# A change to a kernel

A Trainium2 kernel in raw Bass. Each change is traced through the code before it is run; then its result is given, and at the end why.

## The inputs

From the reference program:

~~~python
kernel_name = 'mk_adj_preln_d1_adj_r2_1b1718'
_drawn_inputs = setup_inputs
def setup_inputs(seed: int=0):
    np.random.seed(seed)
    _w = jnp.asarray
    def _rec_inputs():
        import jax
        import jax.numpy as jnp
        _gk = jax.random.key(seed)
        x = -0.0001538 + 1 * jax.random.normal(jax.random.fold_in(_gk, 1), (128, 128, 384), jnp.float32)
        _a = jax.random.bernoulli(jax.random.fold_in(_gk, 2), 0.125, (128, 128, 128))
        _a = jnp.logical_or(_a, jnp.swapaxes(_a, -1, -2))
        _a = jnp.logical_or(_a, jnp.eye(128, dtype=bool))
        adj = _a
        return (x, adj)
    x, adj = _rec_inputs()
    def _L0_gnn_setup():
        import jax, jax.numpy as jnp
        import numpy as np
        B, S, H = (4, 1024, 384)
        NUM_HEADS = 6
        HEAD_SIZE = H // NUM_HEADS
        NEG = -9000000000000000.0
        def _heads(x):
            b, s, _ = x.shape
            return x.reshape(b, s, NUM_HEADS, HEAD_SIZE).transpose(0, 2, 1, 3)
        key = jax.random.key(seed)
        ks = jax.random.split(key, 10)
        seq_inputs = jax.random.normal(ks[0], (B, S, H), dtype=jnp.float32)
        gm = jax.random.randint(ks[1], (B, S, S), 0, 2) > 0
        graph_mask = gm | jnp.eye(S, dtype=bool)[None]
        sc = 1.0 / np.sqrt(H)
        Wq = jax.random.normal(ks[2], (H, H), dtype=jnp.float32) * sc
        bq = jnp.zeros((H,), dtype=jnp.float32)
        Wk = jax.random.normal(ks[3], (H, H), dtype=jnp.float32) * sc
        bk = jnp.zeros((H,), dtype=jnp.float32)
        Wv = jax.random.normal(ks[4], (H, H), dtype=jnp.float32) * sc
        bv = jnp.zeros((H,), dtype=jnp.float32)
        Wf = jax.random.normal(ks[5], (H, H), dtype=jnp.float32) * sc
        bf = jnp.zeros((H,), dtype=jnp.float32)
        return {'seq_inputs': seq_inputs, 'Wq': Wq, 'bq': bq, 'Wk': Wk, 'bk': bk, 'Wv': Wv, 'bv': bv, 'Wf': Wf, 'bf': bf, 'graph_mask': graph_mask}
    _L0_gnn_all = _L0_gnn_setup()
    _L0_gnn_in = {k: v for k, v in _L0_gnn_all.items() if k in ('Wq', 'bq', 'Wk', 'bk', 'Wv', 'bv', 'Wf', 'bf')}
    del _L0_gnn_all
    return {'x': x, 'adj': adj, 'L0_gnn_Wq': _L0_gnn_in['Wq'], 'L0_gnn_bq': _L0_gnn_in['bq'], 'L0_gnn_Wk': _L0_gnn_in['Wk'], 'L0_gnn_bk': _L0_gnn_in['bk'], 'L0_gnn_Wv': _L0_gnn_in['Wv'], 'L0_gnn_bv': _L0_gnn_in['bv'], 'L0_gnn_Wf': _L0_gnn_in['Wf'], 'L0_gnn_bf': _L0_gnn_in['bf']}
def setup_inputs(seed=0):
    import zlib
    import numpy as np
    out = dict(_drawn_inputs(seed))
    spreads = {'L0_gnn_bq': (0.0, 0.8),
     'L0_gnn_bk': (0.0, 0.8),
     'L0_gnn_bv': (0.0, 0.1),
     'L0_gnn_bf': (0.0, 0.1)}
    factors = {}
    for name, (base, spread) in spreads.items():
        noise = np.random.default_rng([zlib.crc32(name.encode()), seed]).standard_normal(out[name].shape)
        drawn = base * np.exp(spread * noise) if base else spread * noise
        out[name] = jnp.asarray(drawn.astype(out[name].dtype))
    for name, factor in factors.items():
        out[name] = (out[name] * factor).astype(out[name].dtype)
    return out
~~~

## The kernel

This version passes the check below. Lines that stand in the diff are not repeated here, as marked.

~~~python
from contextlib import ExitStack
import concourse.bass as bass
# ... lines 3 to 8 stand in the diff
AX = mybir.AxisListType
GRAPHS, NODES, FEAT = 128, 128, 384
HEADS, HEAD = 6, 64
PAIRS = HEADS // 2
KT = FEAT // 128
GROUP = 4
COLS = GROUP * NODES
TILES = 2 * PAIRS
RING = 2 * GROUP
NEG = -9000000000000000.0
# ... lines 19 to 25 stand in the diff
    with ctx:
        def sb(name, shape, dt=F32):
            return ctx.enter_context(nc.sbuf_tensor(name, shape, dt))
        def ps(name, shape):
            return ctx.enter_context(nc.psum_tensor(name, shape, F32))
        def sem(name):
            return ctx.enter_context(nc.semaphore(name))
        w_raw = {n: sb(f"w_raw_{n}", [128, KT, FEAT]) for n in "qkvf"}
        w_hi = {n: sb(f"w_hi_{n}", [128, KT, FEAT], F32R) for n in "qkvf"}
        w_lo = {n: sb(f"w_lo_{n}", [128, KT, FEAT], F32R) for n in "qkvf"}
        qk_bias = sb("qk_bias", [128, 2, PAIRS])
        bv_col = sb("bv_col", [128, KT])
# ... lines 38 to 43 stand in the diff
        x_in = sb("x_in", [128, RING, FEAT])
        x_bias = sb("x_bias", [128, RING, FEAT])
        adj_in = sb("adj_in", [128, 2, GROUP, NODES], U8)
        mask = sb("mask", [128, 2, NODES])
        stats = sb("stats", [128, 2, 6])
        moments = sb("moments", [128, 2, 2])
        rstd = sb("rstd", [128, 2, 2])
        shift = sb("shift", [128, 2, 2])
# ... lines 52 to 58 stand in the diff
        sums = sb("sums", [128, 2, HEADS])
        inv_sums = sb("inv_sums", [128, 2, HEADS])
        pt = sb("pt", [128, HEADS, NODES])
        ct_hi = sb("ct_hi", [128, PAIRS, NODES], F32R)
        ct_lo = sb("ct_lo", [128, PAIRS, NODES], F32R)
        y = sb("y", [128, 2, FEAT])
        ps_s = ps("ps_s", [128, 2, 512])
        ps_pt = ps("ps_pt", [128, 2, 512])
# ... lines 67 to 74 stand in the diff
        ob_ready = sem("ob_ready")
        x_loaded = [sem(f"x_loaded{r}") for r in range(RING)]
        adj_loaded = [sem(f"adj_loaded{p}") for p in range(2)]
        bn_done = sem("bn_done")
        moments_ready = sem("moments_ready")
        rstd_step = sem("rstd_step")
        norm_ready = sem("norm_ready")
        h_ready = sem("h_ready")
        ht_ps = sem("ht_ps")
# ... lines 84 to 89 stand in the diff
        mask_step = sem("mask_step")
        mask_ready = sem("mask_ready")
        scores_ps = sem("scores_ps")
        masked = sem("masked")
        max_ready = sem("max_ready")
        exp_done = sem("exp_done")
        inv_ready = sem("inv_ready")
        probs_ready = sem("probs_ready")
        pt_ps = sem("pt_ps")
        pt_ready = sem("pt_ready")
        ct_ps = sem("ct_ps")
        ct_hi_ready = sem("ct_hi_ready")
        ct_lo_ready = sem("ct_lo_ready")
        proj_ps = sem("proj_ps")
        xb_ready = sem("xb_ready")
        y_ready = sem("y_ready")
        stored = [sem(f"stored{i}") for i in range(2)]
        def valid(u):
            return not isinstance(u, int) or 0 <= u < GRAPHS
# ... lines 109 to 116 stand in the diff
                    slot(base + i, FIRST + i)
            for t in range(LOOP_END, GRAPHS + LATE):
                slot(t, t % RING)
        def turns(u, k, d):
            r = (k + d) % RING
            return 2 * (u - r) + 16
        def group_of(t, k):
            return (k % RING) // GROUP, k % GROUP
        def tiles_of(j):
            return ([0, 1], [2], [3, 4], [5])[j]
        x_rows = x.rearrange("g n f -> n g f")
        out_rows = out.rearrange("g n f -> n g f")
        adj_rows = adj.rearrange("g q k -> q g k")
# ... lines 130 to 143 stand in the diff
                    sp.dma_start(x_in[:, r, :], x_rows[:, bass.ds(u, 1), :].rearrange("n g f -> n (g f)")
                                 ).then_inc(x_loaded[r], 16)
                if k % GROUP == 1 and valid(t + 3):
                    if isinstance(t, int):
                        wait(sp, mask_ready, t - 1)
                    sp.dma_start(adj_in[:, ((k + 3) % RING) // GROUP, :, :], adj_rows[:, bass.ds(t + 3, GROUP), :]
                                 ).then_inc(adj_loaded[((k + 3) % RING) // GROUP], 16)
                if valid(t - LATE):
                    u, r = t - LATE, (k - LATE) % 2
                    wait(sp, y_ready, u + 1)
                    sp.dma_start(out_rows[:, bass.ds(u, 1), :].rearrange("n g f -> n (g f)"), y[:, r, :]
                                 ).then_inc(stored[r], 16)
            slots(sp, slot)
            for r in range(2):
                sp.wait_ge(stored[r], 16 * GRAPHS // 2)
        @block.tensor
        def _(pe):
            mm = nc.tensor.matmul
            def split_product(psum, parts_a, parts_b, inc):
                todo = [(a, b, i) for i in range(KT) for a, b in ((0, 0), (0, 1), (1, 0))]
# ... lines 164 to 176 stand in the diff
                    cols = slice(j * NODES, (j + 1) * NODES)
# ... lines 178 to 188 stand in the diff
                    wait(pe, pt_ready, t - 1)
                    for hd in range(HEADS):
                        bank, at = hd // PAIRS, hd % PAIRS
                        last = nc.tensor.transpose(ps_pt[:, bank, at * NODES:(at + 1) * NODES],
# ... lines 193 to 222 stand in the diff
                    wait(pe, pt_ready, t)
                    wait(pe, ht_lo_ready, min(t + 8, GRAPHS) if isinstance(t, int) else t + 8)
                    for pair in range(PAIRS):
                        for odd in range(2):
                            rows = slice(odd * HEAD, (odd + 1) * HEAD)
                            f = (2 * pair + odd) * HEAD
# ... lines 229 to 237 stand in the diff
                    wait(pe, ct_lo_ready, t)
                    if isinstance(t, int):
                        wait(pe, ht_lo_ready, u)
                    for i in range(KT):
                        last = nc.tensor.transpose(ps_t[:, i * 128:(i + 1) * 128],
                                                   h[:, (k + NORM) % 2, i * 128:(i + 1) * 128], ident[:, :])
                    last.then_inc(ht_ps, 1)
# ... lines 245 to 252 stand in the diff
            slots(pe, slot)
# ... lines 254 to 262 stand in the diff
                    wait(act, pt_ps, t)
                    wait(act, ct_ps, t - 1)
                    activation(pt[:, :, :].rearrange("p (b h) n -> p b (h n)", b=2), ps_pt[:, :, 0:PAIRS * NODES],
                               ACT.Copy).then_inc(pt_ready, 1)
                if valid(t + NORM):
                    u, r = t + NORM, (k + NORM) % RING
                    wait(act, norm_ready, u + 1)
                    wait(act, x_loaded[r], turns(u, k, NORM))
# ... lines 271 to 280 stand in the diff
                    activation(ct_hi[:, :, :].rearrange("p a n -> p (a n)"), ps_t[:, 0:FEAT],
                               ACT.Copy).then_inc(ct_hi_ready, 1)
                if valid(t):
                    b = k % 2
                    wait(act, max_ready, t + 1)
                    wait(act, inv_ready, t - 1)
                    for hd in range(HEADS):
# ... lines 288 to 293 stand in the diff
                    wait(act, ht_ps, u + 1)
                    if j == 0:
                        wait(act, qk_ps, 2 * (t + GROUP))
                        wait(act, v_ps, t + GROUP)
# ... lines 298 to 317 stand in the diff
                    u, r = t - LATE, (k - LATE) % RING
                    wait(dve, proj_ps, u + 1)
                    wait(dve, xb_ready, u + 1)
                    if not isinstance(t, int) or u >= 2:
                        wait(dve, stored[r % 2], 8 * (u - r % 2))
                    tt(y[:, r % 2, :], ps_r[:, 0:FEAT], x_bias[:, r, :], ALU.add).then_inc(y_ready, 1)
                if valid(t):
                    b = k % 2
                    wait(dve, scores_ps, t + 1)
                    wait(dve, mask_ready, t + 1)
                    wait(dve, pt_ps, t - 1)
# ... lines 329 to 335 stand in the diff
                    u, r = t + STATS, (k + STATS) % RING
                    wait(dve, x_loaded[r], turns(u, k, STATS))
                    nc.vector.bn_stats(stats[:, r % 2, :], x_in[:, r, :]).then_inc(bn_done, 1)
                    wait(dve, norm_ready, u - 1)
                    dve.wait_ge(bn_done, u + 1)
                if valid(t):
                    wait(dve, exp_done, t - 1)
                    dve.wait_ge(masked, 2 * t + 2)
                    nc.vector.tensor_reduce(neg_max[:, b, :], s[:, b, :, :], AX.X, ALU.max,
# ... lines 345 to 374 stand in the diff
                    at = slice(ju * NODES, (ju + 1) * NODES)
# ... lines 376 to 382 stand in the diff
            nc.gpsimd.memset(ones[:, :], 1.0).then_inc(pool_const, 1)
            nc.gpsimd.memset(minus_half[:, :], -0.5).then_inc(pool_const, 1)
            pool.wait_ge(pool_const, 3)
# ... lines 386 to 393 stand in the diff
                if valid(t + STATS):
                    wait(pool, moments_ready, t + STATS + 1)
                    wait(pool, h_ready, t + STATS - 1)
                if valid(t + 1):
                    pu, ju = group_of(t + 1, k + 1)
                    if ju == 0:
                        wait(pool, adj_loaded[pu], 2 * (t + 1 - pu * GROUP) + 16)
                    wait(pool, masked, 2 * t)
                if valid(t + XB):
                    r = (k + XB) % RING
                    nc.gpsimd.tensor_tensor(x_bias[:, r, :], x_in[:, r, :], out_bias[:, :], ALU.add
                                            ).then_inc(xb_ready, 1)
                if valid(t + STATS):
                    u, b = t + STATS, (k + STATS) % 2
                    nc.gpsimd.tensor_scalar(rstd[:, b, 0:1], moments[:, b, 1:2], EPS, None, ALU.add
                                            ).then_inc(rstd_step, 1)
                    nc.gpsimd.tensor_scalar(shift[:, b, 0:1], moments[:, b, 0:1], -1.0, None, ALU.mult
                                            ).then_inc(rstd_step, 1)
                if valid(t + 1):
                    nc.gpsimd.tensor_scalar(mask[:, (k + 1) % 2, :], adj_in[:, pu, ju, :], -NEG, NEG,
                                            ALU.mult, ALU.add).then_inc(mask_ready, 1)
                if valid(t + STATS):
                    pool.wait_ge(rstd_step, 3 * u + 2)
                    nc.gpsimd.tensor_tensor(rstd[:, b, 1:2], rstd[:, b, 0:1], minus_half[:, :], ALU.pow
                                            ).then_inc(rstd_step, 1)
                    pool.wait_ge(rstd_step, 3 * u + 3)
                    nc.gpsimd.tensor_tensor(shift[:, b, 1:2], shift[:, b, 0:1], rstd[:, b, 1:2], ALU.mult
                                            ).then_inc(norm_ready, 1)
                if valid(t):
                    b = k % 2
                    wait(pool, inv_ready, t + 1)
# ... lines 425 to 431 stand in the diff
    import concourse.bacc as _bacc
    from concourse import mybir as _mybir
    from concourse.bass_utils import run_bass_kernel_spmd as _run
    nc = _bacc.Bacc("TRN2", target_bir_lowering=False, num_devices=1)
    arrays, args = {}, []
    for name in _INS:
        a = _np.ascontiguousarray(inputs[name])
        arrays[f"in_{name}"] = a
        args.append(nc.dram_tensor(f"in_{name}", a.shape, _mybir.dt.from_np(a.dtype), kind="ExternalInput").ap())
    shape = inputs["x"].shape
    args.append(nc.dram_tensor("out_0", shape, _mybir.dt.float32, kind="ExternalOutput").ap())
    graph_attention(nc, *args)
    r = _run(nc, [arrays], core_ids=[0])
    return r.results[0]["out_0"]
~~~

## The check

Each version is built for the chip and then run in the instruction-level simulator with its race detector on. The run must end, and the outputs must be finite and agree with the reference within bounds. A version can fail by a data race, a semaphore race, a deadlock, NaN or inf, wrong values, a read of memory that it has not written, or a refusal by the build. The simulator fills memory that was never written with NaN and refuses most reads of bytes that still belong to an earlier tile. The race detector takes semaphore waits and drains, with what follows from them, as order. Queue order serves between TensorE's matmuls and transposes, except in the row-tile case below; on another engine it does not order a compute instruction's write after an earlier compute instruction's read, whatever the distance. It also counts as data races, when nothing orders them, two engines on one PSUM bank and 32-partition quadrant, reads included; two matmuls from different row tiles of one tiling mode into one bank and quadrant; and two Pool instructions in which different Q7 cores both read or both write the same 16 partitions, the cores being counted from each operand's start partition. A wait on an engine's compute instruction covers its earlier compute instructions. Most reads of SBUF or PSUM bytes last written under another tensor's name are refused, padding included.

## Change 1, to the kernel above

~~~diff
--- before.py
+++ after.py
@@ -3,6 +3,8 @@
 from concourse import mybir
 F32 = mybir.dt.float32
 F32R = mybir.dt.float32r
+F16 = mybir.dt.float16
+I32 = mybir.dt.int32
 U8 = mybir.dt.uint8
 ALU = mybir.AluOpType
 ACT = mybir.ActivationFunctionType
@@ -19,7 +21,10 @@
 EPS = 1e-5
 SCALE = 1.0 / HEAD ** 0.5
 LOAD, STATS, NORM, LATE = 12, 9, 8, 2
-XB = 6
+XB = 3
+EXPONENT = 0x7F800000
+TOP = 16.0
+TINY = 2.0 ** -100
 FIRST, LOOP_END = 4, 116
 def graph_attention(nc, x, adj, Wq, bq, Wk, bk, Wv, bv, Wf, bf, out):
     ctx = ExitStack()
@@ -38,6 +43,11 @@
         bv_wide = sb("bv_wide", [128, KT, 128])
         bf_row = sb("bf_row", [1, FEAT])
         out_bias = sb("out_bias", [128, FEAT])
+        largest = sb("largest", [128, 2, 3])
+        largest_all = sb("largest_all", [128, 2])
+        power = sb("power", [128, 2])
+        w_scale = sb("w_scale", [128, 2])
+        unscale = sb("unscale", [128, 3])
         ident = sb("ident", [128, 128])
         ones = sb("ones", [128, 128])
         minus_half = sb("minus_half", [128, 1])
@@ -52,7 +62,10 @@
         h = sb("h", [128, 2, FEAT])
         ht_hi = sb("ht_hi", [128, 2, KT, COLS], F32R)
         ht_lo = sb("ht_lo", [128, 2, KT, COLS], F32R)
-        qk = sb("qk", [128, 2, TILES, COLS])
+        q_st = sb("q_st", [128, 2, PAIRS, 2, COLS], F16)
+        k_hi = sb("k_hi", [128, 2, PAIRS, 2, COLS], F16)
+        k_lo = sb("k_lo", [128, 2, PAIRS, 2, COLS], F16)
+        q_low = sb("q_low", [128, 2, COLS], F16)
         v = sb("v", [128, 2, GROUP, FEAT])
         s = sb("s", [128, 2, HEADS, NODES])
         neg_max = sb("neg_max", [128, 2, HEADS])
@@ -67,8 +80,13 @@
         ps_qk = [ps(f"ps_qk{i}", [128, COLS]) for i in range(2)]
         ps_t = ps("ps_t", [128, 512])
         ps_r = ps("ps_r", [128, 512])
-        w_loaded = sem("w_loaded")
-        w_split = sem("w_split")
+        w_loaded = {n: sem(f"w_loaded_{n}") for n in "qkvf"}
+        b_loaded = sem("b_loaded")
+        w_hi_ready = sem("w_hi_ready")
+        w_lo_ready = sem("w_lo_ready")
+        scale_step = sem("scale_step")
+        largest_ready = sem("largest_ready")
+        scale_ready = sem("scale_ready")
         pool_const = sem("pool_const")
         bv_ready = sem("bv_ready")
         ob_ps = sem("ob_ps")
@@ -84,6 +102,9 @@
         ht_hi_ready = sem("ht_hi_ready")
         ht_lo_ready = sem("ht_lo_ready")
         qk_ps = sem("qk_ps")
+        qk_hi_ready = sem("qk_hi_ready")
+        qk_out = sem("qk_out")
+        odd_moved = sem("odd_moved")
         qk_ready = sem("qk_ready")
         v_ps = sem("v_ps")
         v_ready = sem("v_ready")
@@ -109,8 +130,10 @@
         def wait(eng, semaphore, value):
             if not isinstance(value, int) or value > 0:
                 eng.wait_ge(semaphore, value)
-        def slots(eng, slot):
+        def slots(eng, slot, weights=lambda: None):
             for t in range(-LOAD, FIRST):
+                if t == -GROUP:
+                    weights()
                 slot(t, t % RING)
             with eng.Fori(FIRST, LOOP_END - RING + 1, RING) as base:
                 for i in range(RING):
@@ -130,24 +153,31 @@
         block = ctx.enter_context(nc.Block())
         @block.sync
         def _(sp):
-            for n, w in zip("qkvf", (Wq, Wk, Wv, Wf)):
-                sp.dma_start(w_raw[n][:, :, :], w.rearrange("(k p) n -> p k n", p=128)).then_inc(w_loaded, 16)
-            with nc.allow_non_contiguous_dma(reason="three bias vectors, once"):
-                for i, b in enumerate((bq, bk)):
-                    sp.dma_start(qk_bias[:, i, :], b.rearrange("(k p) -> p k", p=128)).then_inc(w_loaded, 16)
-                sp.dma_start(bv_col[:, :], bv.rearrange("(k p) -> p k", p=128)).then_inc(w_loaded, 16)
-            sp.dma_start(bf_row[:, :], bf.rearrange("(a n) -> a n", a=1)).then_inc(w_loaded, 16)
+            def weights():
+                loads = {"v": Wv, "q": Wq, "k": Wk, "f": Wf}
+                for n, w in loads.items():
+                    sp.dma_start(w_raw[n][:, :, :], w.rearrange("(k p) n -> p k n", p=128)).then_inc(w_loaded[n], 16)
+                    if n == "v":
+                        with nc.allow_non_contiguous_dma(reason="three bias vectors, once"):
+                            for i, b in enumerate((bq, bk)):
+                                sp.dma_start(qk_bias[:, i, :], b.rearrange("(k p) -> p k", p=128)
+                                             ).then_inc(b_loaded, 16)
+                            sp.dma_start(bv_col[:, :], bv.rearrange("(k p) -> p k", p=128)).then_inc(b_loaded, 16)
+                        sp.dma_start(bf_row[:, :], bf.rearrange("(a n) -> a n", a=1)).then_inc(b_loaded, 16)
             def slot(t, k):
+                if isinstance(t, int) and t == 3 - LOAD:
+                    weights()
                 if valid(t + LOAD):
                     u, r = t + LOAD, (k + LOAD) % RING
                     wait(sp, xb_ready, u - RING + 1)
                     sp.dma_start(x_in[:, r, :], x_rows[:, bass.ds(u, 1), :].rearrange("n g f -> n (g f)")
                                  ).then_inc(x_loaded[r], 16)
-                if k % GROUP == 1 and valid(t + 3):
+                if k % GROUP == 0 and valid(t + GROUP):
+                    at = (k % RING) // GROUP ^ 1
                     if isinstance(t, int):
-                        wait(sp, mask_ready, t - 1)
-                    sp.dma_start(adj_in[:, ((k + 3) % RING) // GROUP, :, :], adj_rows[:, bass.ds(t + 3, GROUP), :]
-                                 ).then_inc(adj_loaded[((k + 3) % RING) // GROUP], 16)
+                        wait(sp, mask_ready, t)
+                    sp.dma_start(adj_in[:, at, :, :], adj_rows[:, bass.ds(t + GROUP, GROUP), :]
+                                 ).then_inc(adj_loaded[at], 16)
                 if valid(t - LATE):
                     u, r = t - LATE, (k - LATE) % 2
                     wait(sp, y_ready, u + 1)
@@ -164,13 +194,14 @@
                 for n, (a, b, i) in enumerate(todo):
                     last = mm(psum, parts_a[a](i), parts_b[b](i), start=n == 0, stop=n == len(todo) - 1)
                 last.then_inc(*inc)
-            pe.wait_ge(bv_ready, 1)
+            def output_bias():
+                pe.wait_ge(bv_ready, 1)
+                pe.wait_ge(w_loaded["f"], 16)
+                pe.wait_ge(b_loaded, 64)
+                for i in range(KT):
+                    mm(ps_s[:, 0, 0:FEAT], bv_wide[:, i, :], w_raw["f"][:, i, :], start=i == 0, stop=False)
+                mm(ps_s[:, 0, 0:FEAT], ones[0:1, :], bf_row[:, :], start=False, stop=True).then_inc(ob_ps, 1)
             pe.wait_ge(pool_const, 4)
-            for i in range(KT):
-                mm(ps_r[:, 0:FEAT], bv_wide[:, i, :], w_raw["f"][:, i, :], start=i == 0, stop=False)
-            mm(ps_r[:, 0:FEAT], ones[0:1, :], bf_row[:, :], start=False, stop=True).then_inc(ob_ps, 1)
-            pe.wait_ge(w_split, 8)
-            pe.wait_ge(ob_ready, 1)
             def slot(t, k):
                 p, j = group_of(t, k)
                 if valid(t):
@@ -178,11 +209,13 @@
                     if j == 0:
                         wait(pe, qk_ready, 2 * (t + GROUP))
                     wait(pe, masked, 2 * t)
+                    if isinstance(t, int) and t == 0:
+                        wait(pe, ob_ready, 1)
                     for pair in range(PAIRS):
                         for odd in range(2):
-                            rows = slice(odd * HEAD, (odd + 1) * HEAD)
-                            last = mm(ps_s[:, odd, pair * NODES:(pair + 1) * NODES], qk[rows, p, pair, cols],
-                                      qk[rows, p, PAIRS + pair, cols], start=True, stop=True)
+                            for part in (k_hi, k_lo):
+                                last = mm(ps_s[:, odd, pair * NODES:(pair + 1) * NODES], q_st[:, p, pair, odd, cols],
+                                          part[:, p, pair, odd, cols], start=part is k_hi, stop=part is k_lo)
                     last.then_inc(scores_ps, 1)
                 if valid(t - 1):
                     wait(pe, probs_ready, t)
@@ -193,30 +226,37 @@
                                                    s[:, (k - 1) % 2, hd, :], ident[:, :])
                     last.then_inc(pt_ps, 1)
                 g = t - j + GROUP
+                at_h = slice(j * NODES, (j + 1) * NODES)
+                tiles = tiles_of(j)
+                two = len(tiles) == 2
+                done = t + GROUP
                 def qk_tile(tile):
                     wn, pair = "qk"[tile // PAIRS], tile % PAIRS
                     at = slice(pair * 128, (pair + 1) * 128)
-                    n_slot = g - GROUP + j
-                    two = len(tiles_of(j)) == 2
-                    if two and tile == tiles_of(j)[1]:
-                        wait(pe, qk_ready, 2 * (n_slot + GROUP))
+                    if two and tile == tiles[0]:
+                        wait(pe, v_ready, done)
                     else:
-                        wait(pe, qk_ready, 2 * (n_slot + GROUP) - (1 if not two else 2))
+                        wait(pe, qk_out, 2 * done - (0 if two else 1))
                     split_product(ps_qk[tile % 2][:, :],
                                   [lambda i: w_hi[wn][:, i, at], lambda i: w_lo[wn][:, i, at]],
                                   [lambda i: ht_hi[:, 1 - p, i, :], lambda i: ht_lo[:, 1 - p, i, :]],
                                   (qk_ps, 1 if two else 2))
-                if valid(g):
-                    if j == 0:
-                        wait(pe, ht_hi_ready, g + GROUP)
-                        wait(pe, ht_lo_ready, g + GROUP)
+                def v_tile(psum):
+                    split_product(psum, [lambda i: ht_hi[:, 1 - p, i, at_h], lambda i: ht_lo[:, 1 - p, i, at_h]],
+                                  [lambda i: w_hi["v"][:, i, :], lambda i: w_lo["v"][:, i, :]], (v_ps, 1))
+                if valid(g) and j == 0:
+                    wait(pe, ht_hi_ready, g + GROUP)
+                    wait(pe, ht_lo_ready, g + GROUP)
+                if valid(g) and isinstance(t, int) and t == -GROUP:
+                    wait(pe, w_hi_ready, 1)
+                    wait(pe, w_lo_ready, 1)
+                if valid(g) and two:
                     wait(pe, y_ready, t - 1)
                     if isinstance(t, int):
-                        wait(pe, v_ready, t + GROUP)
-                    at = slice(j * NODES, (j + 1) * NODES)
-                    split_product(ps_r[:, 0:FEAT],
-                                  [lambda i: ht_hi[:, 1 - p, i, at], lambda i: ht_lo[:, 1 - p, i, at]],
-                                  [lambda i: w_hi["v"][:, i, :], lambda i: w_lo["v"][:, i, :]], (v_ps, 1))
+                        wait(pe, v_ready, done)
+                    v_tile(ps_r[:, 0:FEAT])
+                if valid(g) and not two:
+                    qk_tile(tiles[0])
                 if valid(t - 1):
                     pp, jj = group_of(t - 1, k - 1 + RING)
                     wait(pe, v_ready, t)
@@ -229,9 +269,20 @@
                             last = mm(ps_t[rows, pair * NODES:(pair + 1) * NODES], v[:, pp, jj, f:f + HEAD],
                                       pt[:, odd * PAIRS + pair, :], start=True, stop=True)
                     last.then_inc(ct_ps, 1)
-                if valid(g):
-                    for tile in tiles_of(j):
+                if valid(g) and isinstance(t, int) and t == -GROUP:
+                    wait(pe, w_hi_ready, 3)
+                    wait(pe, w_lo_ready, 3)
+                if valid(g) and two:
+                    for tile in tiles:
                         qk_tile(tile)
+                if valid(g) and not two:
+                    wait(pe, qk_out, 2 * done)
+                    v_tile(ps_qk[1 - tiles[0] % 2][:, 0:FEAT])
+                if isinstance(t, int) and t == -GROUP:
+                    output_bias()
+                if isinstance(t, int) and t == 0:
+                    wait(pe, w_hi_ready, 4)
+                    wait(pe, w_lo_ready, 4)
                 if valid(t + NORM):
                     u = t + NORM
                     wait(pe, h_ready, u + 1)
@@ -245,8 +296,9 @@
                 if valid(t - 1):
                     wait(pe, ct_hi_ready, t)
                     wait(pe, ct_lo_ready, t)
-                    wait(pe, v_ready, min(t + 5, GRAPHS) if isinstance(t, int) else t + 5)
-                    if isinstance(t, int):
+                    if two and valid(g):
+                        wait(pe, v_ready, t + GROUP + 1)
+                    else:
                         wait(pe, y_ready, t - 1)
                     split_product(ps_r[:, 0:FEAT], [lambda i: ct_hi[:, i, :], lambda i: ct_lo[:, i, :]],
                                   [lambda i: w_hi["f"][:, i, :], lambda i: w_lo["f"][:, i, :]], (proj_ps, 1))
@@ -254,9 +306,13 @@
         @block.scalar
         def _(act):
             activation = nc.scalar.activation
-            act.wait_ge(w_loaded, 16 * 8)
-            for n in "qkvf":
-                activation(w_hi[n][:, :, :], w_raw[n][:, :, :], ACT.Copy).then_inc(w_split, 1)
+            def weights():
+                for n in "vqkf":
+                    act.wait_ge(w_loaded[n], 16)
+                    if n in "qk":
+                        act.wait_ge(scale_ready, 1)
+                    scale = w_scale[:, "qk".index(n):"qk".index(n) + 1] if n in "qk" else 1.0
+                    activation(w_hi[n][:, :, :], w_raw[n][:, :, :], ACT.Copy, scale=scale).then_inc(w_hi_ready, 1)
             def slot(t, k):
                 p, j = group_of(t, k)
                 if valid(t - 1):
@@ -271,10 +327,25 @@
                     wait(act, ht_ps, u - 1)
                     activation(h[:, r % 2, :], x_in[:, r, :], ACT.Relu, bias=shift[:, r % 2, 1:2],
                                scale=rstd[:, r % 2, 1:2]).then_inc(h_ready, 1)
-                if valid(t + GROUP):
+                tiles = tiles_of(j)
+                two = len(tiles) == 2
+                def v_tile():
                     wait(act, v_ps, t + GROUP + 1)
                     wait(act, ct_ps, t - 3)
-                    activation(v[:, 1 - p, j, :], ps_r[:, 0:FEAT], ACT.Copy).then_inc(v_ready, 1)
+                    psum = ps_r if two else ps_qk[1 - tiles[0] % 2]
+                    activation(v[:, 1 - p, j, :], psum[:, 0:FEAT], ACT.Copy).then_inc(v_ready, 1)
+                def qk_tile(tile):
+                    which, pair = tile // PAIRS, tile % PAIRS
+                    count = 1 if two and tile == tiles[0] else 2
+                    wait(act, qk_ps, 2 * (t + GROUP) + count)
+                    if j == 0 and tile == 0:
+                        wait(act, scores_ps, t)
+                    activation((q_st, k_hi)[which][:, 1 - p, pair, 0, :], ps_qk[tile % 2][:, :], ACT.Identity,
+                               bias=qk_bias[:, which, pair:pair + 1]).then_inc(qk_hi_ready, 1 if two else 2)
+                if valid(t + GROUP) and two:
+                    v_tile()
+                if valid(t + GROUP) and not two:
+                    qk_tile(tiles[0])
                 if valid(t - 1):
                     wait(act, ct_ps, t)
                     wait(act, proj_ps, t - 1)
@@ -288,6 +359,11 @@
                         last = activation(s[:, b, hd, :], s[:, b, hd, :], ACT.Exp, bias=neg_max[:, b, hd:hd + 1],
                                           accum_out=sums[:, b, hd:hd + 1])
                     last.then_inc(exp_done, 1)
+                if valid(t + GROUP) and two:
+                    for tile in tiles:
+                        qk_tile(tile)
+                if valid(t + GROUP) and not two:
+                    v_tile()
                 if valid(t + NORM):
                     u = t + NORM
                     pu, ju = group_of(u, k + NORM)
@@ -298,20 +374,47 @@
                     activation(ht_hi[:, pu, :, ju * NODES:(ju + 1) * NODES],
                                ps_t[:, 0:FEAT].rearrange("p (k n) -> p k n", k=KT),
                                ACT.Copy).then_inc(ht_hi_ready, 1)
-            slots(act, slot)
+            slots(act, slot, weights)
         @block.vector
         def _(dve):
             tt = nc.vector.tensor_tensor
-            dve.wait_ge(w_loaded, 16 * 8)
-            nc.vector.tensor_copy(bv_wide[:, :, :], bv_col[:, :].unsqueeze(2).to_broadcast([128, KT, 128])
-                                  ).then_inc(bv_ready, 1)
-            for i, n in enumerate("qkvf"):
-                dve.wait_ge(w_split, i + 1)
-            for n in "qkvf":
-                dve.wait_ge(w_split, 4)
-                tt(w_lo[n][:, :, :], w_raw[n][:, :, :], w_hi[n][:, :, :].bitcast(F32), ALU.subtract).then_inc(w_split, 1)
-            dve.wait_ge(ob_ps, 1)
-            nc.vector.tensor_copy(out_bias[:, :], ps_r[:, 0:FEAT]).then_inc(ob_ready, 1)
+            scalar = nc.vector.tensor_scalar
+            copy = nc.vector.tensor_copy
+            def low_weights(names):
+                for n in names:
+                    dve.wait_ge(w_hi_ready, "vqkf".index(n) + 1)
+                    scale = w_scale[:, "qk".index(n):"qk".index(n) + 1] if n in "qk" else 1.0
+                    nc.vector.scalar_tensor_tensor(out=w_lo[n][:, :, :], in0=w_raw[n][:, :, :], scalar=scale,
+                                                   in1=w_hi[n][:, :, :].bitcast(F32), op0=ALU.mult, op1=ALU.subtract
+                                                   ).then_inc(w_lo_ready, 1)
+            def weights():
+                dve.wait_ge(b_loaded, 64)
+                copy(bv_wide[:, :, :], bv_col[:, :].unsqueeze(2).to_broadcast([128, KT, 128])).then_inc(bv_ready, 1)
+                for i, n in enumerate("qk"):
+                    dve.wait_ge(w_loaded[n], 16)
+                    nc.vector.tensor_reduce(largest[:, i, 0:1], w_raw[n][:, :, :], AX.XY, ALU.max,
+                                            apply_absolute_value=True).then_inc(scale_step, 1)
+                    nc.vector.tensor_reduce(largest[:, i, 1:2], qk_bias[:, i, :], AX.X, ALU.max,
+                                            apply_absolute_value=True).then_inc(scale_step, 1)
+                dve.wait_ge(scale_step, 4)
+                tt(largest[:, :, 2], largest[:, :, 0], largest[:, :, 1], ALU.max).then_inc(scale_step, 1)
+                low_weights("v")
+                dve.wait_ge(largest_ready, 1)
+                scalar(largest[:, :, 2], largest_all[:, :], TINY, None, ALU.max).then_inc(scale_step, 1)
+                dve.wait_ge(scale_step, 6)
+                scalar(power[:, :].bitcast(I32), largest[:, :, 2].bitcast(I32), EXPONENT, None, ALU.bitwise_and
+                       ).then_inc(scale_step, 1)
+                dve.wait_ge(scale_step, 7)
+                nc.vector.reciprocal(w_scale[:, :], power[:, :]).then_inc(scale_step, 1)
+                scalar(unscale[:, 0:2], power[:, :], 1.0 / TOP, None, ALU.mult).then_inc(scale_step, 1)
+                dve.wait_ge(scale_step, 9)
+                scalar(w_scale[:, :], w_scale[:, :], TOP, None, ALU.mult).then_inc(scale_step, 1)
+                scalar(unscale[:, 2:3], unscale[:, 0:1], unscale[:, 1:2], SCALE, ALU.mult, ALU.mult
+                       ).then_inc(scale_step, 1)
+                dve.wait_ge(scale_step, 11)
+                tt(qk_bias[:, :, :], qk_bias[:, :, :], w_scale[:, :].unsqueeze(2).to_broadcast([128, 2, PAIRS]),
+                   ALU.mult).then_inc(scale_ready, 1)
+                low_weights("qkf")
             def slot(t, k):
                 p, j = group_of(t, k)
                 if valid(t - LATE):
@@ -329,7 +432,8 @@
                     for odd in range(2):
                         nc.vector.scalar_tensor_tensor(
                             out=s[:, b, odd * PAIRS:(odd + 1) * PAIRS, :],
-                            in0=ps_s[:, odd, 0:PAIRS * NODES].rearrange("p (h n) -> p h n", h=PAIRS), scalar=SCALE,
+                            in0=ps_s[:, odd, 0:PAIRS * NODES].rearrange("p (h n) -> p h n", h=PAIRS),
+                            scalar=unscale[:, 2:3],
                             in1=mask[:, b:b + 1, :].to_broadcast([128, PAIRS, NODES]), op0=ALU.mult, op1=ALU.add,
                         ).then_inc(masked, 1)
                 if valid(t + STATS):
@@ -345,30 +449,58 @@
                                             negate=True).then_inc(max_ready, 1)
                 if valid(t + STATS):
                     nc.vector.bn_aggr(moments[:, r % 2, :], stats[:, r % 2, :]).then_inc(moments_ready, 1)
-                def qk_tile(tile):
+                tiles = tiles_of(j)
+                two = len(tiles) == 2
+                def count(tile):
+                    return 2 * (t + GROUP) + (1 if two and tile == tiles[0] else 2)
+                def qk_lower(tile):
                     which, pair = tile // PAIRS, tile % PAIRS
-                    two = len(tiles_of(j)) == 2
-                    n = 2 * (t + GROUP) + (1 if two and tile == tiles_of(j)[0] else 2)
-                    wait(dve, qk_ps, n)
-                    if j == 0 and tile == 0:
-                        wait(dve, scores_ps, t)
-                    nc.vector.tensor_scalar(qk[:, 1 - p, tile, :], ps_qk[tile % 2][:, :],
-                                            qk_bias[:, which, pair:pair + 1], None, ALU.add
-                                            ).then_inc(qk_ready, 1 if two else 2)
+                    wait(dve, qk_hi_ready, count(tile))
+                    upper = (q_st, k_hi)[which][:, 1 - p, pair, 0, :]
+                    lower = q_low[:, tile % 2, :] if which == 0 else k_lo[:, 1 - p, pair, 0, :]
+                    nc.vector.scalar_tensor_tensor(out=lower, in0=ps_qk[tile % 2][:, :],
+                                                   scalar=qk_bias[:, which, pair:pair + 1], in1=upper,
+                                                   op0=ALU.add, op1=ALU.subtract).then_inc(qk_out, 1 if two else 2)
+                def qk_stack(tile):
+                    which, pair = tile // PAIRS, tile % PAIRS
+                    top, bottom = slice(0, HEAD), slice(HEAD, 2 * HEAD)
+                    dve.wait_ge(qk_out, count(tile))
+                    inc = 1 if two else 2
+                    if which == 0:
+                        q = q_st[:, 1 - p, pair, :, :]
+                        copy(q[top, 1, :], q_low[bottom, tile % 2, :])
+                        copy(q[bottom, 1, :], q[bottom, 0, :]).then_inc(odd_moved, inc)
+                        dve.wait_ge(odd_moved, count(tile))
+                        copy(q[bottom, 0, :], q_low[top, tile % 2, :]).then_inc(qk_ready, inc)
+                    else:
+                        hi, lo = k_hi[:, 1 - p, pair, :, :], k_lo[:, 1 - p, pair, :, :]
+                        copy(hi[bottom, 1, :], hi[bottom, 0, :])
+                        copy(hi[top, 1, :], hi[bottom, 0, :])
+                        copy(lo[bottom, 1, :], lo[bottom, 0, :])
+                        copy(lo[top, 1, :], lo[bottom, 0, :]).then_inc(odd_moved, inc)
+                        dve.wait_ge(odd_moved, count(tile))
+                        copy(hi[bottom, 0, :], hi[top, 0, :])
+                        copy(lo[bottom, 0, :], lo[top, 0, :]).then_inc(qk_ready, inc)
+                if valid(t + GROUP) and not two:
+                    qk_lower(tiles[0])
                 if valid(t - 1):
                     wait(dve, ct_hi_ready, t)
                     tt(ct_lo[:, :, :].rearrange("p a n -> p (a n)"), ps_t[:, 0:FEAT],
                        ct_hi[:, :, :].rearrange("p a n -> p (a n)").bitcast(F32), ALU.subtract
                        ).then_inc(ct_lo_ready, 1)
-                if valid(t + GROUP):
-                    qk_tile(tiles_of(j)[0])
+                if valid(t + GROUP) and not two:
+                    qk_stack(tiles[0])
                 if valid(t):
                     wait(dve, exp_done, t + 1)
                     wait(dve, probs_ready, t - 1)
                     nc.vector.reciprocal(inv_sums[:, k % 2, :], sums[:, k % 2, :]).then_inc(inv_ready, 1)
-                if valid(t + GROUP):
-                    for tile in tiles_of(j)[1:]:
-                        qk_tile(tile)
+                if valid(t + GROUP) and two:
+                    for tile in tiles:
+                        qk_lower(tile)
+                        qk_stack(tile)
+                if isinstance(t, int) and t == -GROUP:
+                    dve.wait_ge(ob_ps, 1)
+                    copy(out_bias[:, :], ps_s[:, 0, 0:FEAT]).then_inc(ob_ready, 1)
                 if valid(t + NORM):
                     u = t + NORM
                     pu, ju = group_of(u, k + NORM)
@@ -376,7 +508,7 @@
                     wait(dve, ht_hi_ready, u + 1)
                     tt(ht_lo[:, pu, :, at], ps_t[:, 0:FEAT].rearrange("p (k n) -> p k n", k=KT),
                        ht_hi[:, pu, :, at].bitcast(F32), ALU.subtract).then_inc(ht_lo_ready, 1)
-            slots(dve, slot)
+            slots(dve, slot, weights)
         @block.gpsimd
         def _(pool):
             nc.gpsimd.memset(ident[:, :], 0.0).then_inc(pool_const, 1)
@@ -386,8 +518,14 @@
             nc.gpsimd.affine_select(out=ident[:, :], in_=ident[:, :], compare_op=ALU.not_equal, fill=1.0, base=0,
                                     pattern=[[-1, 128]], channel_multiplier=1).then_inc(pool_const, 1)
             pool.wait_ge(pool_const, 4)
-            pool.wait_ge(ob_ready, 1)
+            RMAX = bass.bass_isa.ReduceOp.max
+            def weights():
+                pool.wait_ge(scale_step, 5)
+                nc.gpsimd.partition_all_reduce(largest_all[:, :], largest[:, :, 2], 128, RMAX
+                                               ).then_inc(largest_ready, 1)
             def slot(t, k):
+                if isinstance(t, int) and t == -XB:
+                    pool.wait_ge(ob_ready, 1)
                 if valid(t + XB):
                     wait(pool, h_ready, t + XB + 1)
                     wait(pool, y_ready, t - 1)
@@ -425,7 +563,7 @@
                     nc.gpsimd.tensor_tensor(s[:, b, :, :], s[:, b, :, :],
                                             inv_sums[:, b, :].unsqueeze(2).to_broadcast([128, HEADS, NODES]),
                                             ALU.mult).then_inc(probs_ready, 1)
-            slots(pool, slot)
+            slots(pool, slot, weights)
 _INS = ["x", "adj"] + [f"L0_gnn_{n}" for n in ("Wq", "bq", "Wk", "bk", "Wv", "bv", "Wf", "bf")]
 def kernel(**inputs):
     import numpy as _np
~~~

### Trace

1. Hunks in order.
- F16, I32; `XB` 6→3; `EXPONENT`, `TOP`, `TINY`.
- New tiles `largest`, `largest_all`, `power`, `w_scale`, `unscale`.
- `qk` (fp32) replaced by fp16 `q_st`, `k_hi`, `k_lo`, `q_low`.
- Semaphores: `w_loaded[n]`, `b_loaded`, `w_hi_ready`, `w_lo_ready`, `scale_*`, `largest_ready`, `qk_hi_ready`, `qk_out`, `odd_moved`.
- `slots` calls `weights()` at t=-4.
- SP: weights at t=-9; adj load moved to k%4==0.
- PE: `output_bias` into `ps_s` bank 0; K=128 fp16 scores; V tile in `ps_r` (j=0,2) or the spare `ps_qk` (j=1,3); projection wait changed.
- ACT: scaled `w_hi`; evacuates upper q/k and V.
- DVE: scale chain, `qk_lower`, `qk_stack`, `out_bias` copy.
- Pool: `partition_all_reduce`; `ob_ready` wait at t=-3.

2. Do x loads deadlock with `XB=3`? SP at slot t loads u=t+12 after `xb_ready >= t+5`. Pool produces x_bias(t+4) in slot t+1, after `h_ready >= t+5`, `y_ready >= t`, and at t+1=-3 `ob_ready`. DVE first needs x(t+12) in slot t+3. SP is blocked before storing y(t-2); DVE waits for that store for y(t), in slot t+2. Pool slot t+1 also waits `moments_ready >= t+11` (DVE slot t+1), `masked >= 2t+2` (DVE slot t) and `h_ready >= t+9` (ACT slot t). All precede DVE slot t+2. First case: t=-4 needs `xb_ready` 1 from Pool slot -3, needing x(6) stats; x(0..7) are loaded by t=-5. No cycle. x_in reuse: stats(u-8) precede h(u-8), which precedes x_bias(u-8).

3. Adj. t=-4 loads graphs 0..3 into `at`=0 (k=4); t=0 loads 4..7 into 1. Inside the loop there is no `mask_ready` wait. Slot t overwrites graphs t-4..t-1, whose masks Pool read by slot t-2. SP has just waited `xb_ready >= t+5`, from Pool slot t+1, and a wait covers earlier instructions. For t=116,120 `wait(sp, mask_ready, t)` covers. Count: graph 8, pu=0 needs 32, the second load. It agrees.

4. Prologue chain. DVE at -4: reduces (1..4), max (5), Pool all-reduce, ACT `w_hi` v, `low_weights("v")`, then 6, 7, 8–9, 10–11, `scale_ready`. Each step has its wait. The rewrite of `largest[:, :, 2]` follows `largest_ready`, which covers Pool's read and transitively step 5. In-place `w_scale` waits 9. `qk_bias` is rewritten after 11, above the reduce reads. ACT waits `scale_ready` before q, k and therefore before any bias use. PE waits `w_hi_ready`/`w_lo_ready` 1, 3, 4 in the order v,q,k,f, matching both producers. `ob_ps` comes late in PE slot -4, after tiles 0,1, whose waits are `v_ready` 0 and `qk_out` 0. `scores` at t=0 wait `ob_ready` before overwriting `ps_s`. Closed.

5. Counters: each slot adds 2 to `qk_ps`, `qk_hi_ready`, `qk_out`, `odd_moved`, `qk_ready`; after slot t the value is 2(t+5). Waits at odd values: in a one-tile slot (j=1, done=t+4), `qk_out >= 2*done-1` refers to the previous two-tile slot, which increments by 1s. For t=-3: value 1, tile 0 lower done, bank `ps_qk[0]` free for tile 2. Reachable. For j=3: tile 5 uses bank 1; previous tiles are 3 (bank 1, first) and 4. `2*done-1` marks tile 3. Right bank. V then goes to bank 1-(tile%2) after `qk_out >= 2*done`: j=1 bank 1 after tile 1; j=3 bank 0 after tile 4. Both agree.

6. Two-tile slots. j=2: tile 3 into bank 1, last holding V of j=1, waits `v_ready >= done`, the count after slot t-1. Tile 4 into bank 0 waits `qk_out >= 2*done`, tile 2 read. j=0: tile 0 bank 0 held V of j=3; tile 1 bank 1 held tile 5. Same waits. ACT versus DVE on one bank: DVE reads after `qk_hi_ready`; ACT's next read follows a PE write ordered after `qk_out`. No overlap.

7. `ps_r`. In a two-tile slot, V write waits `y_ready >= t-1`, the read of proj(t-2); projection waits `v_ready >= t+5`. In a one-tile slot the projection waits `y_ready >= t-1`. Last slots (t≥124, g=128 invalid) take the `else`. Cycle test at t=1: PE projection waits ct_hi/ct_lo; ACT order is pt, h, tile upper, ct_hi; PE order is scores, transposes, tile, ct. DVE: mask, lower, ct_lo. Consistent. At j=0 ACT's exp precedes uppers; DVE's `ht_lo` at slot end waits `ht_hi`, last on ACT. PE's `ht_lo_ready >= t+8` comes from slot t-1. No cycle.

8. SBUF reuse. `q_st[1-p]` tile 0 upper waits `scores_ps >= t`; later ACT writes follow it. DVE writes follow `qk_hi_ready`, transitively after that wait. `q_low[:, tile%2]`: tile 2 (slot j=1) overwrites slot 0, read by tile 0's copies, the last being `copy(q[bottom, 0, :], q_low[top, ...])`. Between them tile 1's `dve.wait_ge(qk_out, ...)` waits on a later DVE instruction, covering those reads. Next group's tile 0 and 1 are far behind many such waits. In `qk_stack`, the overwrite of `q[bottom,0]` waits `odd_moved`, covering its reader and, through `qk_out`, the `in1=upper` read. For k, `odd_moved` on the fourth copy covers the three before it. This is the riskiest access and it is closed.

9. Values. Head even: q stack = [hi_even; lo_even], k = [k_even; k_even]; odd slot: [lo_odd; hi_odd] against [k_odd; k_odd]. Two matmuls (k_hi `start`, k_lo `stop`) give (hi+lo)·(k_hi+k_lo). Each pair's group closes before the next `start` clears the bank's bits, and the Trainium skill, PSUM — Partial Sum Buffer, states that only bits are cleared, data stays. All bytes of `q_st`, `k_hi`, `k_lo` are written. Scaling: weights and bias times 16/power, max below 32. Power is about 2 (bias max ≈2.5); q about 8×, far from 65504. `unscale[2]` = power_q·power_k/256·SCALE undoes it. Scaling by powers of two keeps `w_lo` exact.

10. Legality. PSUM stays at 8 banks. SBUF: fp16 3×2×3×2×512×2 = 36864 plus 2048, against 24576 removed; growth 14336 B. Total: weights 55296, x rings 24576, ht 24576, v 12288, qk 38912, s 6144, rest about 22000: near 184 KB, below 208 KiB. Copies shift 64 partitions with one input each, so the two-input quadrant rule does not apply; `qk_lower` has one PSUM input and starts at partition 0. `unscale[:,0:1]`, `unscale[:,1:2]` share fp32. On `partition_all_reduce`, the bitwise op on an I32 view, and the Q7 core rule for that instruction, the Trainium skill does not say; its Pool neighbours touch other tiles.

11. No fault was found in printed lines. Remaining risk lies in the builder's treatment of `partition_all_reduce`, the bitwise scalar and fp16 outputs. The riskiest access, overwriting `q[bottom, 0, :]`, is closed by `dve.wait_ge(odd_moved, count(tile))`. The version is expected to pass.

Verdict before the run: it passes the check (chance of passing: 66 in 100).

### Result

The version passed the check.

## Why change 1 passed

A near version failed with a data race:

~~~text
RaceCondition: Single-core race (core 0)
WRITE(q_st) without proper synchronization with prior op READ(q_st) which is DVE instruction #35, but this WRITE is only synchronized with DVE instructions through #34.
Prior Instruction I-2912 : DVE TensorCopy wait:S[qk_out]>=1 out=[dt.float16@q_st_set+393728:[[6144, 64], [1, 512]]] in=[dt.float16@q_st_set+393216:[[6144, 64], [1, 512]]] 
Current Instruction I-2914 : DVE TensorCopy out=[dt.float16@q_st_set+393216:[[6144, 64], [1, 512]]] in=[dt.float16@q_low_set:[[512, 64], [1, 512]]]  update:S[qk_ready]++1
~~~

From that version to this one (the hunks that bear on the fault; 3 others are left out):

~~~diff
--- before.py
+++ after.py
@@ -105,4 +105,5 @@
         qk_hi_ready = sem("qk_hi_ready")
         qk_out = sem("qk_out")
+        odd_moved = sem("odd_moved")
         qk_ready = sem("qk_ready")
         v_ps = sem("v_ps")
@@ -464,16 +466,20 @@
                     top, bottom = slice(0, HEAD), slice(HEAD, 2 * HEAD)
                     dve.wait_ge(qk_out, count(tile))
+                    inc = 1 if two else 2
                     if which == 0:
                         q = q_st[:, 1 - p, pair, :, :]
-                        copy(q[bottom, 1, :], q[bottom, 0, :])
-                        copy(q[top, 1, :], q_low[bottom, :])
-                        last = copy(q[bottom, 0, :], q_low[top, :])
+                        copy(q[top, 1, :], q_low[bottom, tile % 2, :])
+                        copy(q[bottom, 1, :], q[bottom, 0, :]).then_inc(odd_moved, inc)
+                        dve.wait_ge(odd_moved, count(tile))
+                        copy(q[bottom, 0, :], q_low[top, tile % 2, :]).then_inc(qk_ready, inc)
                     else:
-                        for part in (k_hi, k_lo):
-                            kk = part[:, 1 - p, pair, :, :]
-                            copy(kk[bottom, 1, :], kk[bottom, 0, :])
-                            copy(kk[top, 1, :], kk[bottom, 0, :])
-                            last = copy(kk[bottom, 0, :], kk[top, 0, :])
-                    last.then_inc(qk_ready, 1 if two else 2)
+                        hi, lo = k_hi[:, 1 - p, pair, :, :], k_lo[:, 1 - p, pair, :, :]
+                        copy(hi[bottom, 1, :], hi[bottom, 0, :])
+                        copy(hi[top, 1, :], hi[bottom, 0, :])
+                        copy(lo[bottom, 1, :], lo[bottom, 0, :])
+                        copy(lo[top, 1, :], lo[bottom, 0, :]).then_inc(odd_moved, inc)
+                        dve.wait_ge(odd_moved, count(tile))
+                        copy(hi[bottom, 0, :], hi[top, 0, :])
+                        copy(lo[bottom, 0, :], lo[top, 0, :]).then_inc(qk_ready, inc)
                 if valid(t + GROUP) and not two:
                     qk_lower(tiles[0])
~~~

The tightest place is `qk_stack`, where VectorE rearranges a q tile in place. `q[bottom, 0, :]` first holds the upper part of the odd head, which has to be copied to `q[bottom, 1, :]` before `q_low[top, tile % 2, :]` overwrites it. The rule is the check's, and the message shows it: on VectorE, queue order does not order a write after an earlier read. Only a semaphore wait or a drain does.

The near version had no such wait. I-2912, `copy(q[bottom, 1, :], q[bottom, 0, :])`, reads `q_st` at 393216 = 64 × 6144, the start of partition 64. I-2914, `copy(q[bottom, 0, :], q_low[top, :])`, writes the same 64 × 512 elements. Its only order came from `qk_out >= 1`, which reaches DVE instruction #34, the `qk_lower` op, while the read is #35.

This version moves the read to second place, adds `.then_inc(odd_moved, inc)` to it, and puts `dve.wait_ge(odd_moved, count(tile))` before the overwrite. For tile 0 at t = -4, both the increment and the count are 1. The k branch waits on its fourth copy, which covers the three before it. Without that wait the branch would likely race as well (not run). The Trainium skill, VectorE: DVE Perf Modes, measures a same-engine read-after-write hazard and does not say whether a write after a read harms the chip.

The trace in hindsight. Step 8 decided it: it named the overwrite of `q[bottom, 0, :]` and the `odd_moved` wait, the pair in the near version's message.

Step 2's first case holds: Pool slot -3 needs `moments_ready >= 7`, the stats of x(6), which SP loads in slot -6. Step 10's "rest about 22000" is too high: the remaining tiles total about 20300 B per partition, giving about 182100 B, still below the limit. Step 10 is also false in saying that nothing is stated on the bitwise op: the page on DVE scalar operands and raw-bit mode states that AND is exact on the 32-bit lane and that an immediate is then a raw 32-bit pattern.

Step 3's adj count and step 4's prologue waits rest on printed lines. So do steps 2 and 7, since every line marked in the listing stands in the diff. The pass settles, for the build and simulator only, the doubts on `partition_all_reduce`, the I32 `bitwise_and` and fp16 outputs.

When a change adds in-place copies on VectorE that overwrite a region an earlier copy read, find a semaphore increment on that reader or a later VectorE compute instruction and a wait on it before the overwrite, or an explicit drain between the two; a wait on the producer before the reader does not cover it.
